# A change to a kernel

A Trainium2 kernel in Tile for eight cores. Each change is traced through the code before it is run; then its result is given, and at the end why.

## The inputs

From the reference program:

~~~python
kernel_name = 'mk_sandwich_d1_jaxref_r4_60825c'
~~~

The reference program's inputs, by name, type and shape, before any split over the cores:

~~~text
L0_attn_hidden_states: bfloat16 [4, 1024, 512]
L0_attn_Wq: bfloat16 [2048, 512]
L0_attn_bq: bfloat16 [2048]
L0_attn_Wk: bfloat16 [512, 512]
L0_attn_bk: bfloat16 [512]
L0_attn_Wv: bfloat16 [512, 512]
L0_attn_bv: bfloat16 [512]
L0_attn_Wo: bfloat16 [512, 2048]
L0_ffn_gate_w: bfloat16 [32, 512]
L0_ffn_bias_corr: bfloat16 [32]
L0_ffn_up_w: bfloat16 [32, 256, 512]
L0_ffn_down_w: bfloat16 [32, 512, 256]
L0_ffn_shared_up_w: bfloat16 [1024, 512]
L0_ffn_shared_down_w: bfloat16 [512, 1024]
~~~

## The kernel

This version passes the check below.

~~~python
import contextlib
import numpy as np
import concourse.bass as bass
import concourse.tile as tile
from concourse import mybir
from concourse.libnrt import PhysicalAddress, get_dma_mask_from_physical, logical_to_physical_core_id
F = mybir.dt.float32
B = mybir.dt.bfloat16
U32 = mybir.dt.uint32
A = mybir.AluOpType
AF = mybir.ActivationFunctionType
X = mybir.AxisListType.X
PSUM = bass.MemoryType.PSUM
POOL = mybir.EngineType.Pool
GROUPS = [list(range(8))]
PAD = -(2.0 ** 99)
HIT = -(2.0 ** 100)
def input_shard_spec():
    c8 = ("core_a", "core_b", "hbm")
    return {
        "L0_attn_hidden_states": (("core_a", "core_b"), "hbm", None),
        "L0_attn_Wq": (c8, None),
        "L0_attn_Wo": (None, c8),
        "L0_ffn_up_w": (c8, None, None),
        "L0_ffn_down_w": (c8, None, None),
        "L0_ffn_shared_up_w": (c8, None),
        "L0_ffn_shared_down_w": (None, c8),
    }
def _phys(arm, rank):
    return logical_to_physical_core_id(arm.logical - arm.logical % 8 + rank)
def _mask(arm, src, dst):
    return get_dma_mask_from_physical(_phys(arm, src), _phys(arm, dst))
def _send(cc, arm, dst_rank, out_ap, in_ap, sem, **kw):
    pa = PhysicalAddress.from_phys(_phys(arm, dst_rank))
    cc.remote_dma(out_ap, in_ap, remote_sem=sem, pid=pa.pnc, routing_id=pa.rid,
                  dma_engine_mask=_mask(arm, arm.logical % 8, dst_rank), **kw)
def _constants():
    p = np.arange(128)
    e, rt = p // 32, p % 32
    c = {}
    c["ident"] = np.eye(128)
    c["tri"] = (p[:, None] <= p[None, :])
    same = e[:, None] == e[None, :]
    c["pre"] = same & (rt[:, None] < rt[None, :])
    c["inc"] = same & (rt[:, None] <= rt[None, :])
    c["iota"] = np.tile(np.arange(256)[None, :], (128, 1))
    c["row"] = 128 * rt[:, None]
    cb = np.concatenate([np.asarray(v, np.float32) for v in c.values()], 1)
    cols, off = {}, 0
    for k, v in c.items():
        cols[k] = (off, v.shape[1])
        off += v.shape[1]
    f = {}
    f["slot"] = p[:, None] + 128 * np.arange(2)[None, :]
    f["trash"] = 3968.0 + p[:, None] + 128 * (np.arange(8)[None, :] % 2)
    cf = np.concatenate([np.asarray(v, np.float32) for v in f.values()], 1)
    off = 0
    for k, v in f.items():
        cols[k] = (off, v.shape[1])
        off += v.shape[1]
    return cb, cf, cols
def kernel(tc, ins, outs):
    import ml_dtypes
    nc = tc.nc
    V = nc.vector
    i = {k[3:]: v[tuple(slice(None) for _ in v.shape)] for k, v in ins.items()}
    out = outs[0][:, :, :]
    xin = i["attn_hidden_states"]
    cb_, cf_, ccol = _constants()
    ctb = nc.inline_tensor(cb_.astype(ml_dtypes.bfloat16), name="ctb")
    ctf = nc.inline_tensor(cf_, name="ctf")
    xg = nc.dram_tensor("xg", [4096, 512], B)
    dense = nc.dram_tensor("dense", [4096 + 256, 512], B)
    with contextlib.ExitStack() as st:
        sb = st.enter_context(tc.tile_pool(name="sb", bufs=1))
        wk = st.enter_context(tc.tile_pool(name="wk", bufs=2))
        ps = st.enter_context(tc.tile_pool(name="ps", bufs=1, space=PSUM))
        def trp():
            return ps.tile([128, 8, 128], B, name="tr", tag="mm", bufs=4)
        def mmp(shape):
            return ps.tile(shape, F, name="mm", tag="mm", bufs=4)
        def pair(which):
            return ps.tile([128, 2, 512], F, name="pr" + which, tag="pr" + which)
        def after(dma, ins):
            tc.add_manual_dep(dma.ins, ins.ins.name,
                              mybir.DependencyInfo(mybir.DependencyClass.Sync, mybir.DependencyReason.DATA),
                              reason="the send takes the DMA engines first")
        def transpose8(blocks, dst, eng):
            tp = trp()
            for n, b_ in enumerate(blocks):
                nc.tensor.transpose(tp[:, n, :], b_, ident)
            n = len(blocks)
            src = tp[:, 0:n, :]
            if len(dst.shape) == 4:
                src = src.rearrange("p (b c) f -> p b c f", b=dst.shape[1])
            if eng == "a":
                nc.scalar.copy(dst, src)
            else:
                V.tensor_copy(dst, src)
        x = sb.tile([128, 4, 512], B, name="x")
        cst = sb.tile([128, cb_.shape[1]], B, name="cst")
        csf = sb.tile([128, cf_.shape[1]], F, name="csf")
        early = sb.tile([128, 16384], B, name="early", tag="FIN")
        def part_of(o, cnt, pat=None, **kw):
            ap = early[:, o:o + cnt]
            return ap.rearrange(pat, **kw) if pat else ap
        xnT = part_of(0, 2048, "p (a f) -> p a f", a=4)
        wkvn = part_of(2048, 4096, "p (n b f) -> p n b f", n=2, b=4)
        wkv = part_of(6144, 4096, "p (n c f) -> p n c f", n=2, c=4)
        wqs = part_of(10240, 1024)
        won = part_of(11264, 1024, "p (a f) -> p a f", a=4)
        sun = part_of(12288, 512)
        sdn = part_of(12800, 512, "p (a f) -> p a f", a=4)
        wqn = part_of(13312, 1024, "p (a f) -> p a f", a=2)
        xT = part_of(14336, 2048, "p (t a f) -> p t a f", t=4, a=4)
        eun = sb.tile([128, 4, 2, 512], B, name="eun", tag="HS")
        edn = sb.tile([128, 4, 4, 256], B, name="edn", tag="YE")
        ld = nc.sync.dma_start
        la = nc.scalar.dma_start
        ld(out=cst[:, 0:128], in_=ctb[:, 0:128])
        nc.scalar.preload_act_table_set("natural_log_exp_and_others")
        for n, name in enumerate(("attn_Wk", "attn_Wv")):
            for b2 in range(2):
                nc.gpsimd.dma_start(out=wkvn[:, n, 2 * b2:2 * b2 + 2, :], in_=i[name].rearrange("(b p) c -> p b c", p=128)[:, 2 * b2:2 * b2 + 2, :])
        brow = sb.tile([2, 1024], B, name="brow")
        V.memset(brow[:, 0:512], 1.0)
        for t in range(4):
            ld(out=x[:, t, :], in_=xin[0, t * 128:(t + 1) * 128, :])
            if t < 2:
                ld(out=brow[0:1, t * 512:t * 512 + 512], in_=i["attn_bk" if t == 0 else "attn_bv"].unsqueeze(0))
        ld(out=wqn, in_=i["attn_Wq"].rearrange("(h p) c -> p h c", p=128))
        gwn = sb.tile([32, 512], B, name="gwn")
        la(out=gwn[:], in_=i["ffn_gate_w"])
        bqn = sb.tile([16, 128], B, name="bqn")
        gbr = sb.tile([1, 32], B, name="gbr")
        ld(out=won, in_=i["attn_Wo"].rearrange("(o p) e -> p o e", p=128))
        ld(out=sun, in_=i["ffn_shared_up_w"])
        ld(out=sdn, in_=i["ffn_shared_down_w"].rearrange("(o p) e -> p o e", p=128))
        nc.gpsimd.dma_start(out=bqn[:], in_=i["attn_bq"].rearrange("(h d) -> h d", d=128))
        nc.gpsimd.dma_start(out=gbr[:], in_=i["ffn_bias_corr"].unsqueeze(0))
        ld(out=cst[:, 128:], in_=ctb[:, 128:])
        ld(out=csf[:], in_=ctf[:])
        zero = sb.tile([128, 544], B, name="zero")
        nc.gpsimd.memset(zero[:], 0.0)
        def C(name):
            o, n = ccol[name]
            return (csf if name in ("slot", "trash") else cst)[:, o:o + n]
        ident = C("ident")
        iota = C("iota")
        ones = sb.tile([128, 128], B, name="ones")
        V.memset(ones[:], 1.0)
        wu = sb.tile([128, 512], B, name="wu")
        V.memset(wu[:], 0.0)
        def const(v, name):
            t_ = sb.tile([128, 1], F, name=name)
            V.memset(t_[:], v)
            return t_
        eps5, eps6, neg1, one = const(1e-5, "eps5"), const(1e-6, "eps6"), const(-1.0, "neg1"), const(1.0, "one")
        def ln_stats(src, name, mv=None):
            srcs = src if isinstance(src, list) else [src]
            s6 = wk.tile([128, 2, 6], F, name=name + "6", tag="s6")
            for k, part_ in enumerate(srcs):
                V.bn_stats(s6[:, k, :], part_)
            if mv is None:
                mv = wk.tile([128, 2], F, name=name + "mv", tag="mv")[:]
            V.bn_aggr(mv, s6[:, 0:len(srcs), :])
            rs = wk.tile([128, 1], F, name=name + "rs", tag="rs", bufs=4)
            nc.scalar.activation(rs[:], mv[:, 1:2], AF.Ln, bias=eps5[:])
            nc.scalar.activation(rs[:], rs[:], AF.Exp, scale=-0.5)
            return mv, rs
        st.enter_context(tc.manual_schedule(engines={mybir.EngineType.PE, mybir.EngineType.Activation, mybir.EngineType.DVE, POOL}))
        xn = sb.tile([128, 4, 512], B, name="xn", tag="N")
        mvx = sb.tile([128, 4, 2], F, name="mvx")
        big = sb.tile([128, 16384], B, name="big", tag="BIG")
        sqT = big[:, 0:8192].rearrange("p (h f) -> p h f", h=16)
        wqT = big[:, 8192:16384].rearrange("p (h c f) -> p h c f", h=16, c=4)
        wqd = big[:, 8192:16384].rearrange("p (r f) -> p r f", r=8)
        def xn_turn(t, eng):
            transpose8([xn[:, t, cc * 128:cc * 128 + 128] for cc in range(4)], xnT[:, :, t * 128:t * 128 + 128], eng)
        def wkv_turn(n, b2, eng):
            transpose8([wkvn[:, n, 2 * b2 + b, cc * 128:cc * 128 + 128] for b in range(2) for cc in range(4)],
                       wkv[:, n, :, b2 * 256:b2 * 256 + 256].rearrange("p c (b f) -> p b c f", b=2), eng)
        def warm(n):
            wp = pair("n")
            for _ in range(n):
                nc.tensor.matmul(wp[:, 0, :], lhsT=ones[:], rhs=wu[:], start=True, stop=True)
        def ln1(t):
            _, rs = ln_stats(x[:, t, :], f"l1{t}", mvx[:, t, :])
            return lambda: V.tensor_scalar(xn[:, t, :], x[:, t, :], mvx[:, t, 0:1], rs[:], A.subtract, A.mult)
        warm(6)
        turn = [ln1(0)]
        wkv_turn(0, 0, "v")
        turn[0]()
        wkv_turn(0, 1, "a")
        xn_turn(0, "a")
        turn = [ln1(1)]
        wkv_turn(1, 0, "v")
        turn[0]()
        bvb = sb.tile([128, 4, 128], F, name="bvb")
        def own_wq():
            transpose8([wqn[:, h, cc * 128:cc * 128 + 128] for h in range(2) for cc in range(4)],
                       wqs.rearrange("p (h f) -> p h f", f=128), "a")
            with tc.collective(replica_groups=GROUPS, shared_outs=[wqd], sems=1, stream="wq") as cc_:
                (s0,) = cc_.sems
                inc = cc_.remote_dma_broadcast_einops(wqd, wqs, remote_sem=s0, repeat="R p f -> S p R f")
                wq_sent = cc_.last_trigger
                cc_.wait_inc(s0, inc, acquire=[wqd])
            after(ld(out=eun[:], in_=i["ffn_up_w"].rearrange("e (h p) d -> p e h d", p=128)), wq_sent)
            after(ld(out=edn[:], in_=i["ffn_down_w"].rearrange("e (o p) h -> p e o h", p=128)), wq_sent)
        gwT = sb.tile([128, 4, 32], B, name="gwT")
        bq = sb.tile([128, 16], F, name="bq")
        bq1 = sb.tile([128, 16], F, name="bq1")
        def small_turns():
            gwp = ps.tile([128, 8, 128], B, name="gwp", tag="prn")
            for cc in range(4):
                nc.tensor.transpose(gwp[:, cc, 0:32], gwn[:, cc * 128:cc * 128 + 128], ident[0:32, 0:32])
            V.tensor_copy(gwT[:], gwp[:, 0:4, 0:32])
            bqp = ps.tile([128, 8, 128], B, name="bqp", tag="pra")
            nc.tensor.transpose(bqp[:, 0, 0:16], bqn[:], ident[0:16, 0:16])
            V.tensor_copy(bq[:], bqp[:, 0, 0:16])
            V.tensor_scalar(bq1[:], bq[:], 1.0, None, A.add)
        wonp = sb.tile([128, 2, 4, 128], B, name="wonp")
        def wkvT(n, cc):
            return wkv[:, n, cc, :]
        sk = sb.tile([128, 4, 512], B, name="sk", tag="S")
        vx = sb.tile([128, 4, 4, 129], B, name="vx", tag="T")
        nc.gpsimd.memset(vx[:, :, :, 128:129], 1.0)
        for t in range(4):
            kp = mmp([128, 512])
            for cc in range(4):
                nc.tensor.matmul(kp[:], lhsT=xnT[:, cc, t * 128:t * 128 + 128], rhs=wkvT(0, cc), start=cc == 0, stop=False)
            nc.tensor.matmul(kp[:], lhsT=ones[0:2, :], rhs=brow[:, 0:512], start=False, stop=True)
            ek = wk.tile([128, 512], B, name="ek", tag="em")
            nc.scalar.activation(ek[:], kp[:], AF.Exp, bias=neg1[:])
            V.scalar_tensor_tensor(out=sk[:, t, :], in0=ek[:], scalar=1.0, in1=kp[:], op0=A.min, op1=A.max)
            if t == 0:
                wkv_turn(1, 1, "a")
                xn_turn(1, "v")
                bvp = mmp([128, 512])
                nc.tensor.matmul(bvp[:], lhsT=ones[0:1, :], rhs=brow[0:1, 512:1024], start=True, stop=True)
                nc.scalar.copy(bvb[:].rearrange("p g e -> p (g e)"), bvp[:])
                own_wq()
                turn = [ln1(2), ln1(3)]
            elif t < 3:
                xn_turn(t + 1, "a")
            if t == 1:
                small_turns()
            vp = mmp([128, 512])
            for cc in range(4):
                nc.tensor.matmul(vp[:], lhsT=xnT[:, cc, t * 128:t * 128 + 128], rhs=wkvT(1, cc), start=cc == 0, stop=cc == 3)
            V.tensor_tensor(vx[:, t, :, 0:128], vp[:].rearrange("p (g e) -> p g e", g=4), bvb[:], A.add)
            if t == 0:
                turn[0]()
                turn[1]()
        for a in range(2):
            for hh in range(2):
                for c in range(2):
                    nc.gpsimd.tensor_copy(wonp[:, a, :, 64 * c + 32 * hh:64 * c + 32 * hh + 32],
                                          won[:, :, 128 * hh + 64 * a + 32 * c:128 * hh + 64 * a + 32 * c + 32])
        def woT(h):
            return wst[:, h // 2, (h % 2) * 512:(h % 2) * 512 + 512]
        def wg(h):
            return wst[:, h // 2, 1024 + (h % 2) * 64:1024 + (h % 2) * 64 + 64]
        def suT(hb, cc):
            return sst[:, hb, cc * 128:cc * 128 + 128]
        def sdT(hb):
            return sst[:, hb, 512:1024]
        kv = sb.tile([128, 4, 129], B, name="kv")
        ksb = sb.tile([128, 4, 32], B, name="ksb")
        def qhead(h):
            qp = mmp([128, 512])
            for cc in range(4):
                nc.tensor.matmul(qp[:], lhsT=wqT[:, h, cc, :], rhs=xnT[:, cc, :], start=cc == 0, stop=cc == 3)
            eq = wk.tile([128, 512], B, name="eq", tag="eq", bufs=3)
            nc.scalar.activation(eq[:], qp[:], AF.Exp, bias=bq[:, h:h + 1])
            em = wk.tile([128, 512], B, name="em", tag="em")
            V.tensor_scalar(em[:], eq[:], 1.0, None, A.min)
            V.scalar_tensor_tensor(out=sqT[:, h, :], in0=qp[:], scalar=bq1[:, h:h + 1], in1=em[:], op0=A.add, op1=A.max)
        rr = {}
        def norm(j):
            np_ = pair("n")[:, 0, :]
            for q4 in range(4):
                nc.tensor.matmul(np_[32 * q4:32 * q4 + 32, :], lhsT=ksb[:, j // 2, :], rhs=sqT[:, 2 * j + q4 % 2, :],
                                 start=True, stop=True, tile_position=(0, 32 * q4))
            r = rr[j] = wk.tile([128, 512], F, name="r", tag="r")
            nc.scalar.activation(r[:], np_, AF.Ln, bias=eps6[:])
            nc.scalar.activation(r[:], r[:], AF.Exp, scale=-1.0)
        def attend(j):
            ap_ = pair("a")
            for a in range(2):
                for q4 in range(4):
                    c0 = 64 * a + 32 * (q4 // 2)
                    nc.tensor.matmul(ap_[32 * q4:32 * q4 + 32, a, :], lhsT=kv[:, j // 2, c0:c0 + 32], rhs=sqT[:, 2 * j + q4 % 2, :],
                                     start=True, stop=True, tile_position=(0, 32 * q4))
            V.tensor_tensor(sqT[:, 2 * j:2 * j + 2, :], ap_[:], rr[j][:].unsqueeze(1).broadcast_to([128, 2, 512]), A.mult)
        zps = {}
        def proj(t, heads=range(16)):
            if t not in zps:
                if t == 0:
                    zps[t] = mmp([128, 512])[:], mmp([128, 64])[:]
                elif t == 3:
                    zps[t] = pair("a")[:, 0, :], mmp([128, 64])[:]
                else:
                    both = pair("na"[t % 2])
                    zps[t] = both[:, 0, :], both[:, 1, 0:64]
            z, lz = zps[t]
            for h in heads:
                at = sqT[:, h, t * 128:t * 128 + 128]
                nc.tensor.matmul(z, lhsT=at, rhs=woT(h), start=h == 0, stop=h == 15)
                if t < 3:
                    nc.tensor.matmul(lz, lhsT=at, rhs=wg(h), start=h == 0, stop=h == 15)
            if t == 3:
                for h in heads:
                    nc.tensor.matmul(lz, lhsT=sqT[:, h, t * 128:t * 128 + 128], rhs=wg(h), start=h == 0, stop=h == 15)
        gbg = sb.tile([128, 2, 32], F, name="gbg")
        gb, ngs = gbg[:, 0, :], gbg[:, 1, :]
        lx = sb.tile([128, 4, 32], F, name="lx")
        def gate_terms():
            gbp = mmp([128, 2, 32])
            nc.tensor.matmul(gbp[:, 0, :], lhsT=ones[0:1, :], rhs=gbr[:], start=True, stop=True)
            for cc in range(4):
                nc.tensor.matmul(gbp[:, 1, :], lhsT=ones[:], rhs=gwT[:, cc, :], start=cc == 0, stop=cc == 3)
            V.tensor_copy(gb, gbp[:, 0, :])
            V.tensor_scalar(ngs, gbp[:, 1, :], -1.0, None, A.mult)
            lxp = mmp([128, 4, 32])
            for t in range(4):
                for cc in range(4):
                    nc.tensor.matmul(lxp[:, t, :], lhsT=xT[:, t, cc, :], rhs=gwT[:, cc, :], start=cc == 0, stop=cc == 3)
            V.tensor_copy(lx[:], lxp[:])
        qhead(0)
        qhead(1)
        kvs = sb.tile([128, 516], B, name="kvs")
        for g2 in range(2):
            kvp = mmp([128, 2, 129])
            for gg in range(2):
                g = g2 * 2 + gg
                for t in range(4):
                    nc.tensor.matmul(kvp[:, gg, :], lhsT=sk[:, t, g * 128:g * 128 + 128], rhs=vx[:, t, g, :], start=t == 0, stop=t == 3)
            if g2:
                V.tensor_copy(kvs[:, g2 * 258:g2 * 258 + 258], kvp[:].rearrange("p g e -> p (g e)"))
            else:
                nc.scalar.copy(kvs[:, g2 * 258:g2 * 258 + 258], kvp[:].rearrange("p g e -> p (g e)"))
        kvr = sb.tile([128, 516], B, name="kvr")
        with tc.collective(replica_groups=GROUPS, shared_outs=[kvr[:]], sems=1, stream="kv") as cc_:
            (s0,) = cc_.sems
            for arm in tc.SwitchCoreId([POOL], n=128):
                r_ = arm.logical % 8
                _send(cc_, arm, r_ ^ 1, kvr[:], kvs[:], s0)
                cc_.wait_inc(s0, _mask(arm, r_ ^ 1, r_).bit_count(), acquire=[kvr[:]])
        wst = sb.tile([128, 8, 1152], B, name="wst", tag="WO")
        sst = sb.tile([128, 8, 1024], B, name="sst")
        wos = sb.tile([128, 1152], B, name="wos")
        sos = sb.tile([128, 1024], B, name="sos")
        transpose8([wonp[:, h, ob, :] for h in range(2) for ob in range(4)],
                   wos[:, 0:1024].rearrange("p (h f) -> p h f", f=128), "v")
        transpose8([sun[:, cc * 128:cc * 128 + 128] for cc in range(4)] + [sdn[:, ob, :] for ob in range(4)],
                   sos[:].rearrange("p (h f) -> p h f", f=128), "a")
        wgp = mmp([128, 2, 32])
        for h in range(2):
            for ob in range(4):
                nc.tensor.matmul(wgp[:, h, :], lhsT=wonp[:, h, ob, :], rhs=gwT[:, ob, :], start=ob == 0, stop=ob == 3)
        wgo = wos[:, 1024:1152].rearrange("p (h a f) -> p h a f", h=2, a=2)
        V.tensor_copy(wgo[:, :, 0, :], wgp[:])
        V.tensor_tensor(wgo[:, :, 1, :], wgp[:], wgo[:, :, 0, :], A.subtract)
        with tc.collective(replica_groups=GROUPS, shared_outs=[wst[:]], sems=1, stream="wo") as cc_:
            (s0,) = cc_.sems
            inc = cc_.remote_dma_broadcast_einops(wst[:], wos[:], remote_sem=s0, repeat="R p f -> S p R f")
            cc_.wait_inc(s0, inc, acquire=[wst[:]])
        with tc.collective(replica_groups=GROUPS, shared_outs=[sst[:]], sems=1, stream="sh") as cc_:
            (s0,) = cc_.sems
            inc = cc_.remote_dma_broadcast_einops(sst[:], sos[:], remote_sem=s0, repeat="R p f -> S p R f")
            wo_sent = cc_.last_trigger
            cc_.wait_inc(s0, inc, acquire=[sst[:]])
        dflat = dense[:, :].rearrange("(a b) c -> a (b c)", b=34).rearrange("a (n f) -> a n f", n=32)
        for n in range(4):
            after(ld(out=dflat[:, 8 * n:8 * n + 8, :], in_=zero[:].unsqueeze(1).broadcast_to([128, 8, 544])), wo_sent)
        for j in range(8):
            if j == 1:
                V.tensor_tensor(kv[:].rearrange("p g e -> p (g e)"), kvs[:], kvr[:], A.add)
                V.tensor_copy(ksb[:], kv[:, :, 128:129].broadcast_to([128, 4, 32]))
            if j > 0:
                qhead(2 * j)
                qhead(2 * j + 1)
            if j > 1:
                attend(j - 2)
            if j > 0:
                norm(j - 1)
        for t in (0, 2):
            transpose8([x[:, t + k, cc * 128:cc * 128 + 128] for k in range(2) for cc in range(4)],
                       xT[:, t:t + 2].rearrange("p t a f -> p (t a) f"), "a")
        proj(0, range(0, 4))
        attend(6)
        norm(7)
        gate_terms()
        proj(0, range(4, 10))
        attend(7)
        proj(0, range(10, 14))
        x1 = sb.tile([128, 4, 512], F, name="x1")
        x1n = sb.tile([128, 4, 512], B, name="x1n", tag="S")
        x1T = sb.tile([128, 4, 512], B, name="x1T", tag="T")
        mall = sb.tile([128, 32, 4], B, name="mall")
        wall = sb.tile([128, 32, 4], B, name="wall")
        gsp = sb.tile([128, 4, 12], F, name="gsp")
        mkp = sb.tile([128, 4, 36], F, name="mkp")
        m8 = sb.tile([128, 2, 4, 8], F, name="m8")
        nc.gpsimd.memset(gsp[:], PAD)
        nc.gpsimd.memset(mkp[:], PAD)
        nc.gpsimd.memset(mkp[:, :, 32:33], HIT)
        scp = sb.tile([128, 4, 33], F, name="scp")
        nc.gpsimd.memset(scp[:, :, 32:33], 1e-20)
        cs = sb.tile([128, 4], F, name="cs")
        xgp = xg[:, :].rearrange("(r t p) c -> t r p c", r=8, t=4)
        def norms(t):
            zp, lz = zps[t]
            u = x1[:, t, :]
            s6 = wk.tile([128, 6], F, name=f"s6{t}", tag="s6")
            V.bn_stats(s6[:], zp)
            yield
            mv = wk.tile([128, 2], F, name=f"mv{t}", tag="mva")
            V.bn_aggr(mv[:], s6[:])
            rs = wk.tile([128, 1], F, name=f"rsa{t}", tag="rsa")
            nc.scalar.activation(rs[:], mv[:, 1:2], AF.Ln, bias=eps5[:])
            nc.scalar.activation(rs[:], rs[:], AF.Exp, scale=-0.5)
            yield
            V.scalar_tensor_tensor(out=u, in0=zp, scalar=rs[:], in1=x[:, t, :], op0=A.mult, op1=A.add)
            V.tensor_tensor(cs[:, t:t + 1], mv[:, 0:1], rs[:], A.mult)
            yield
            nmu = wk.tile([128, 1], F, name="nmu", tag="nmu")
            V.scalar_tensor_tensor(out=nmu[:], in0=cs[:, t:t + 1], scalar=-1.0, in1=mvx[:, t, 0:1], op0=A.mult, op1=A.subtract)
            sq = wk.tile([128, 512], B, name="sq", tag="eq", bufs=3)
            rs2 = wk.tile([128, 1], F, name=f"rsb{t}", tag="rsb")
            nc.scalar.activation(sq[:], u, AF.Square, bias=nmu[:], accum_out=rs2[:])
            nc.scalar.activation(rs2[:], rs2[:], AF.Ln, scale=1.0 / 512, bias=eps5[:])
            nc.scalar.activation(rs2[:], rs2[:], AF.Exp, scale=-0.5)
            lg = wk.tile([128, 32], F, name="lg", tag="lg")
            V.scalar_tensor_tensor(out=lg[:], in0=lz[:, 0:32], scalar=rs[:], in1=lx[:, t, :], op0=A.mult, op1=A.add)
            yield
            V.scalar_tensor_tensor(out=lg[:], in0=lz[:, 32:64], scalar=rs[:], in1=lg[:], op0=A.mult, op1=A.add)
            yield
            V.scalar_tensor_tensor(out=lg[:], in0=ngs, scalar=nmu[:], in1=lg[:], op0=A.mult, op1=A.subtract)
            sc = scp[:, t, 0:32]
            nc.scalar.activation(sc, lg[:], AF.Exp, scale=rs2[:])
            nc.scalar.activation(sc, sc, AF.Ln, bias=one[:])
            nc.scalar.activation(sc, sc, AF.Exp, scale=-1.0)
            yield
            nr = wk.tile([128, 1], F, name="nr", tag="nr")
            V.tensor_tensor(nr[:], nmu[:], rs2[:], A.mult)
            nc.scalar.activation(x1n[:, t, :], u, AF.Identity, scale=rs2[:], bias=nr[:])
            yield
        def route(t0):
            tt = slice(t0, t0 + 2)
            sc = scp[:, tt, 0:32]
            scc = wk.tile([128, 2, 32], F, name="scc", tag="scc")
            V.tensor_tensor(scc[:], sc, gb.unsqueeze(1).broadcast_to([128, 2, 32]), A.add)
            yield
            v4 = scc[:].rearrange("p t (g k) -> p (t g) k", k=4)
            mx = wk.tile([128, 16, 2], F, name="mx", tag="mx")
            sm = wk.tile([128, 16, 2], F, name="sm", tag="sm")
            V.tensor_tensor(mx[:], v4[:, :, 0:2], v4[:, :, 2:4], A.max)
            V.tensor_tensor(sm[:], v4[:, :, 0:2], v4[:, :, 2:4], A.add)
            yield
            ga = wk.tile([128, 16], F, name="ga", tag="ga")
            gm = wk.tile([128, 16], F, name="gm", tag="gm")
            V.tensor_tensor(ga[:], mx[:, :, 0], mx[:, :, 1], A.add)
            V.tensor_tensor(gm[:], sm[:, :, 0], sm[:, :, 1], A.max)
            yield
            V.tensor_tensor(gsp[:, tt, 0:8], ga[:].rearrange("p (t g) -> p t g", g=8), gm[:].rearrange("p (t g) -> p t g", g=8), A.max)
            yield
            for t in (t0, t0 + 1):
                V.max(m8[:, 0, t, :], gsp[:, t, :])
            yield
            V.memset(m8[:, 0, tt, 4:8], PAD)
            yield
            gr = wk.tile([128, 2, 12], F, name="gr", tag="gr")
            for t in (t0, t0 + 1):
                V.match_replace(gr[:, t - t0, :], m8[:, 0, t, :], gsp[:, t, :], HIT)
            yield
            for t in (t0, t0 + 1):
                V.scalar_tensor_tensor(out=mkp[:, t, 0:32].rearrange("p (g k) -> p g k", k=4),
                                       in0=gr[:, t - t0, 0:8].unsqueeze(2).broadcast_to([128, 8, 4]), scalar=HIT,
                                       in1=v4[:, 8 * (t - t0):8 * (t - t0) + 8], op0=A.is_equal, op1=A.mult)
            yield
            for t in (t0, t0 + 1):
                V.max(m8[:, 1, t, :], mkp[:, t, :])
            yield
            V.memset(m8[:, 1, tt, 4:8], PAD)
            yield
            mr = wk.tile([128, 2, 36], F, name="mr", tag="mr")
            for t in (t0, t0 + 1):
                V.match_replace(mr[:, t - t0, :], m8[:, 1, t, :], mkp[:, t, :], HIT)
            yield
            w = wk.tile([128, 2, 33], F, name="w", tag="w")
            ss = wk.tile([128, 2, 2], F, name="ss", tag="ss")
            for t in (t0, t0 + 1):
                V.scalar_tensor_tensor(out=w[:, t - t0, :], in0=mr[:, t - t0, 0:33], scalar=HIT, in1=scp[:, t, :],
                                       op0=A.is_equal, op1=A.mult, accum_out=ss[:, t - t0, 0:1])
            V.tensor_scalar(mall[:, :, tt], mr[:, :, 0:32].rearrange("p t e -> p e t"), HIT, None, A.is_equal)
            yield
            V.reciprocal(ss[:, :, 1], ss[:, :, 0])
            yield
            V.scalar_tensor_tensor(out=wall[:, :, tt].rearrange("p e t -> p t e"), in0=w[:, :, 0:32], scalar=2.5,
                                   in1=ss[:, :, 1:2].broadcast_to([128, 2, 32]), op0=A.mult, op1=A.mult)
            yield
        def together(*gens):
            gens = list(gens)
            while gens:
                for g in list(gens):
                    if next(g, gens) is gens:
                        gens.remove(g)
        def zipped(first, second):
            for _ in first:
                next(second, None)
        def spread(cc_, a):
            inc = cc_.remote_dma_broadcast_einops(xgp[a], x1n[:, a, :], remote_sem=cc_.sems[a], repeat="R p f -> S R p f", exact_deps=True)
            cc_.wait_inc(cc_.sems[a], inc, acquire=[xgp[a]])
        euT = sb.tile([128, 4, 2, 4, 128], B, name="euT")
        edT = sb.tile([128, 4, 2, 512], B, name="edT")
        xx = sb.tile([128, 8192], B, name="xx", tag="WO")
        xe = xx[:, 0:4096].rearrange("p (s f) -> p s f", s=8)
        xeT = xx[:, 4096:8192].rearrange("p (e c f) -> p e c f", e=4, c=4)
        hs = sb.tile([128, 8, 512], B, name="hs")
        def blocks(n, bank=None, tile_=None):
            e = n // 2
            tp = tile_ or (ps.tile([128, 8, 128], B, name="tr" + bank, tag="pr" + bank) if bank else trp())
            if n % 2 == 0:
                src = [eun[:, e, hb, cc * 128:cc * 128 + 128] for hb in range(2) for cc in range(4)]
                dst = euT[:, e, :, :, :].rearrange("p h c f -> p (h c) f")
            else:
                src = [edn[:, e, ob, hb * 128:hb * 128 + 128] for hb in range(2) for ob in range(4)]
                dst = edT[:, e, :, :].rearrange("p h (o f) -> p (h o) f", f=128)
            for k, b_ in enumerate(src):
                nc.tensor.transpose(tp[:, k, :], b_, ident)
            return lambda copy=nc.scalar.copy: copy(dst, tp[:, 0:8, :])
        def x1_turn(t, k):
            tp = trp()
            for c8 in range(4 * k):
                nc.tensor.transpose(tp[:, c8, :], x1n[:, t + c8 // 4, c8 % 4 * 128:c8 % 4 * 128 + 128], ident)
            return lambda: nc.scalar.copy(x1T[:, :, t * 128:(t + k) * 128].rearrange("p c (t f) -> p t c f", t=k),
                                          tp[:, 0:4 * k, :].rearrange("p (t c) f -> p t c f", t=k))
        def squared_relu(dst, h, half=False):
            rl = wk.tile([128, 256 if half else 512], B, name="rl", tag="em")
            nc.scalar.activation(rl[:], h, AF.Relu)
            V.scalar_tensor_tensor(out=dst, in0=h, scalar=0.0, in1=rl[:], op0=A.max, op1=A.mult)
        def share_up(hb, on_act=False, between=None):
            up = mmp([128, 512])
            for cc in range(4):
                if cc == 2 and between:
                    between()
                nc.tensor.matmul(up[:], lhsT=suT(hb, cc), rhs=x1T[:, cc, :], start=cc == 0, stop=cc == 3)
            def done():
                if on_act:
                    rl = wk.tile([128, 512], F, name="rl2", tag="r")
                    nc.scalar.activation(rl[:], up[:], AF.Relu)
                    nc.scalar.activation(hs[:, hb, :], rl[:], AF.Square)
                else:
                    squared_relu(hs[:, hb, :], up[:])
            return done
        with tc.collective(replica_groups=GROUPS, shared_outs=[xg[:, :]], sems=4, stream="xg") as cc_:
            proj(0, range(14, 16))
            proj(1)
            together(norms(0))
            spread(cc_, 0)
            proj(2)
            together(norms(1))
            spread(cc_, 1)
            r01 = route(0)
            proj(3)
            zipped(norms(2), r01)
            spread(cc_, 2)
            cp_ = [blocks(0)]
            early_turns = [x1_turn(0, 2), x1_turn(2, 1)]
            cp_.append(blocks(1))
            for k, _ in enumerate(norms(3)):
                next(r01, None)
                if k == 6:
                    for done in early_turns:
                        done()
            spread(cc_, 3)
            x1_turn(3, 1)()
        cp_ += [blocks(2, "n"), blocks(3, "a")]
        r23 = route(2)
        for done in cp_[0:3]:
            done()
        together(r01, r23)
        cwp = mmp([128, 2, 128])
        nc.tensor.matmul(cwp[:, 0, :], lhsT=mall[:].rearrange("p e t -> p (e t)"), rhs=C("tri"), start=True, stop=True)
        nc.tensor.matmul(cwp[:, 1, :], lhsT=wall[:].rearrange("p e t -> p (e t)"), rhs=ident, start=True, stop=True)
        cw = sb.tile([128, 2, 128], B, name="cw")
        V.tensor_copy(cw[:], cwp[:])
        win = sb.tile([128, 2, 128], B, name="win")
        with tc.collective(replica_groups=GROUPS, shared_outs=[win[:]], sems=1, stream="wt") as cc_:
            (s0,) = cc_.sems
            inc = cc_.remote_dma_broadcast_einops(win[:].rearrange("p a f -> p (a f)"), cw[:].rearrange("p a f -> p (a f)"), remote_sem=s0,
                                                  rearrange="R (S e t) f -> S (e R t) f", sizes=dict(e=4, t=4))
            cc_.wait_inc(s0, inc, acquire=[win[:]])
        cp_[3](V.tensor_copy)
        sup = share_up(0, True)
        cin, wsl = win[:, 0, :], win[:, 1, :]
        cpp = mmp([128, 2])
        nc.tensor.matmul(cpp[:, 0:1], lhsT=C("pre"), rhs=cin[:, 127:128], start=True, stop=True)
        nc.tensor.matmul(cpp[:, 1:2], lhsT=C("inc"), rhs=cin[:, 127:128], start=True, stop=True)
        cpi = sb.tile([128, 2], F, name="cpi")
        V.tensor_copy(cpi[:], cpp[:])
        oa = sb.tile([128, 256], B, name="oa")
        oh = sb.tile([128, 256], B, name="oh")
        cpb = sb.tile([128, 128], B, name="cpb")
        nc.scalar.activation(cpb[:], ones[:], AF.Copy, scale=cpi[:, 0:1])
        V.tensor_scalar(oa[:], iota, cpi[:, 1:2], None, A.is_ge)
        V.scalar_tensor_tensor(out=oh[:], in0=iota, scalar=cpi[:, 0:1], in1=oa[:], op0=A.is_ge, op1=A.subtract)
        sup()
        blocks(4, "n")()
        il = sb.tile([128, 8], F, name="il")
        gidx = sb.tile([128, 8], U32, name="gidx")
        def ohs(s):
            e, hf = s // 2, s % 2
            return oh[32 * e:32 * e + 32, hf * 128:hf * 128 + 128], slice(32 * e, 32 * e + 32)
        part = sb.tile([128, 4, 8, 512], B, name="part", tag="BIG")
        dv = dense[0:4096, :].rearrange("(s t p) c -> t s p c", s=8, t=4)
        fin = early[:].rearrange("p (r f) -> p r f", r=8)
        rs_block = contextlib.ExitStack()
        rs = rs_block.enter_context(tc.collective(replica_groups=GROUPS, shared_outs=[part[:], fin[:, 1:8, :]], sems=11, stream="rs"))
        def gather(e):
            for s in (2 * e, 2 * e + 1):
                nc.gpsimd.indirect_dma_start(out=xe[:, s, :], out_offset=None, in_=xg[:, :],
                                             in_offset=bass.IndirectOffsetOnAxis(ap=gidx[:, s:s + 1], axis=0))
        for e in range(4):
            if e == 1:
                cp_ = [blocks(5, "a")]
            if e == 2:
                sup = share_up(1, True)
                cp_[0]()
                sup()
            gp = mmp([128, 2, 129])
            for hf in range(2):
                l_, pr = ohs(2 * e + hf)
                tp_ = (pr.start, 0)
                nc.tensor.matmul(gp[:, hf, 0:128], lhsT=l_, rhs=cin[pr, :], start=True, stop=False, tile_position=tp_)
                nc.tensor.matmul(gp[:, hf, 0:128], lhsT=l_, rhs=cpb[pr, :], start=False, stop=True, tile_position=tp_)
                nc.tensor.matmul(gp[:, hf, 128:129], lhsT=l_, rhs=C("row")[pr, :], start=True, stop=True, tile_position=tp_)
            for hf in range(2):
                s = 2 * e + hf
                j1 = wk.tile([128, 128], B, name="j1", tag="j1")
                V.tensor_scalar(j1[:], gp[:, hf, 0:128], C("slot")[:, hf:hf + 1], 0.0, A.is_le, A.add, accum_out=il[:, s:s + 1])
            s2 = slice(2 * e, 2 * e + 2)
            V.tensor_tensor(gidx[:, s2], il[:, s2], gp[:, :, 128], A.add)
            if e < 3:
                gather(e)
        gqs = [pair("n"), pair("a")]
        def gq(s):
            return gqs[s // 4][:, s // 2 % 2, s % 2 * 128:s % 2 * 128 + 128]
        for s in range(8):
            l_, pr = ohs(s)
            nc.tensor.matmul(gq(s), lhsT=l_, rhs=wsl[pr, :], start=True, stop=True, tile_position=(pr.start, 0))
        ws = sb.tile([128, 8], F, name="ws")
        inv = sb.tile([128, 8], F, name="inv")
        sidx = sb.tile([128, 8], U32, name="sidx")
        def weights(e):
            for s in (2 * e, 2 * e + 1):
                j2 = wk.tile([128, 128], F, name="j2", tag="j2")
                V.scalar_tensor_tensor(out=j2[:], in0=iota[:, 0:128], scalar=il[:, s:s + 1], in1=gq(s), op0=A.is_equal, op1=A.mult, accum_out=ws[:, s:s + 1])
        ht = sb.tile([128, 4, 2, 256], B, name="ht", tag="N")
        ye = sb.tile([128, 8, 512], B, name="ye", tag="YE")
        def fetch(e):
            for hf in range(2):
                transpose8([xe[:, e * 2 + hf, cc * 128:cc * 128 + 128] for cc in range(4)],
                           xeT[:, e, :, hf * 128:hf * 128 + 128], "va"[hf])
        def up_e(e):
            if e:
                hp = mmp([128, 2, 256])
                for hb in range(2):
                    for cc in range(4):
                        nc.tensor.matmul(hp[:, hb, :], lhsT=euT[:, e, hb, cc, :], rhs=xeT[:, e, cc, :], start=cc == 0, stop=cc == 3)
                squared_relu(ht[:, e, :, :].rearrange("p h f -> p (h f)"), hp[:].rearrange("p h f -> p (h f)"))
                return
            hps = []
            for hf in range(2):
                hp = mmp([128, 2, 128])
                for hb in range(2):
                    for cc in range(4):
                        nc.tensor.matmul(hp[:, hb, :], lhsT=euT[:, e, hb, cc, :], rhs=xeT[:, e, cc, hf * 128:hf * 128 + 128], start=cc == 0, stop=cc == 3)
                hps.append(hp)
            for hf in range(2):
                rl = wk.tile([128, 2, 128], B, name="rl", tag="em")
                nc.scalar.activation(rl[:], hps[hf][:], AF.Relu)
                V.scalar_tensor_tensor(out=ht[:, e, :, hf * 128:hf * 128 + 128], in0=hps[hf][:], scalar=0.0, in1=rl[:], op0=A.max, op1=A.mult)
        def down_e(e):
            if e == 0:
                yps = [mmp([128, 512])[:] for _ in range(2)]
            else:
                yp = pair("na"[e % 2])
                yps = [yp[:, hf, :] for hf in range(2)]
            first = None
            for hf in range(2):
                for hb in range(2):
                    nc.tensor.matmul(yps[hf], lhsT=ht[:, e, hb, hf * 128:hf * 128 + 128], rhs=edT[:, e, hb, :], start=hb == 0, stop=hb == 1)
            for hf in range(2):
                s = e * 2 + hf
                if hf:
                    V.tensor_scalar(ye[:, s, :], yps[hf], ws[:, s:s + 1], None, A.mult)
                else:
                    nc.scalar.activation(ye[:, s, :], yps[hf], AF.Copy, scale=ws[:, s:s + 1])
                sc_ = nc.gpsimd.indirect_dma_start(out=dense[:, :], out_offset=bass.IndirectOffsetOnAxis(ap=sidx[:, s:s + 1], axis=0),
                                                   in_=ye[:, s, :], in_offset=None, compute_op=A.add)
                if hf:
                    tc.declare_no_dep(sc_.ins, first.ins, reason="the two halves of an expert hold different tokens")
                first = sc_
        blocks(6)()
        blocks(7)()
        fetch(0)
        weights(0)
        V.tensor_scalar(inv[:], il[:], 128.0, None, A.is_ge)
        V.tensor_tensor(inv[:], inv[:], C("trash"), A.mult)
        V.tensor_tensor(sidx[:], inv[:], gidx[:], A.add)
        up_e(0)
        fetch(1)
        down_e(0)
        gather(3)
        sup = share_up(2)
        up_e(1)
        for e in range(1, 4):
            weights(e)
        sup()
        sup = share_up(3)
        fetch(2)
        down_e(1)
        sup()
        up_e(2)
        sup = share_up(4)
        fetch(3)
        down_e(2)
        sup()
        up_e(3)
        for t in range(4):
            V.tensor_scalar(x1[:, t, :], x1[:, t, :], cs[:, t:t + 1], None, A.subtract)
        sup = share_up(5)
        down_e(3)
        sup()
        for hb in range(6, 8):
            share_up(hb)()
        sps = []
        def share_down(t, hbs=range(8)):
            if hbs[0] == 0:
                if t == 0:
                    sps.append([pair(w)[:, 0, 0:256] for w in "na"])
                elif t == 3:
                    sps.append([mmp([128, 256])[:] for _ in range(2)])
                else:
                    whole = mmp([128, 512])
                    sps.append([whole[:, 0:256], whole[:, 256:512], whole[:]])
            for hb in hbs:
                if t in (0, 3):
                    for k in range(2):
                        nc.tensor.matmul(sps[t][k], lhsT=hs[:, hb, t * 128:t * 128 + 128], rhs=sdT(hb)[:, k * 256:k * 256 + 256], start=hb == 0, stop=False)
                else:
                    nc.tensor.matmul(sps[t][2], lhsT=hs[:, hb, t * 128:t * 128 + 128], rhs=sdT(hb), start=hb == 0, stop=False)
        for t in range(3):
            share_down(t)
        def piece(a):
            inc = rs.remote_dma_broadcast_einops(part[:, a], dv[a], remote_sem=rs.sems[a], rearrange="R S p f -> S p R f", local_sem=rs.sems[8])
            rs.wait_inc(rs.sems[a], inc, acquire=[part[:, a]])
        for a in range(3):
            piece(a)
        ov = out.rearrange("b s c -> (b s) c").rearrange("(r t p) c -> t p r c", t=4, p=128)
        def give(arm, t, done):
            cols = slice(t * 512, t * 512 + 512)
            _send(rs, arm, 0, fin[:, arm.logical % 8, cols], fin[:, 0, cols], rs.sems[4 + t], local_sem=done)
        for t in range(4):
            if t in (1, 2):
                share_down(3, range(4 * t - 4, 4 * t))
            sp = sps[t]
            halved = t in (0, 3)
            for k, dst in enumerate(sp[0:2] if halved else sp[2:3]):
                for r_ in range(8):
                    nc.tensor.matmul(dst, lhsT=ident, rhs=part[:, t, r_, k * 256:k * 256 + 256] if halved else part[:, t, r_, :], start=False, stop=r_ == 7)
            mv, rsf = ln_stats(sp[0:2] if halved else sp[2], f"l4{t}")
            nm = wk.tile([128, 1], F, name="nm", tag="nm")
            za = wk.tile([128, 256], F, name="za", tag="r")[:]
            zb = wk.tile([128, 256], F, name="zb", tag="zb")[:]
            mid, end = t * 512 + 256, t * 512 + 512
            nc.scalar.activation(zb, sp[1], AF.Copy, scale=rsf[:])
            V.scalar_tensor_tensor(out=nm[:], in0=mv[:, 0:1], scalar=-1.0, in1=rsf[:], op0=A.mult, op1=A.mult)
            V.scalar_tensor_tensor(out=za, in0=sp[0], scalar=rsf[:], in1=x1[:, t, 0:256], op0=A.mult, op1=A.add)
            nc.scalar.activation(fin[:, 0, t * 512:mid], za, AF.Identity, bias=nm[:])
            V.scalar_tensor_tensor(out=fin[:, 0, mid:end], in0=zb, scalar=nm[:], in1=x1[:, t, 256:512], op0=A.add, op1=A.add)
            if t == 0:
                for arm in tc.SwitchCoreId([POOL], n=128):
                    if arm.logical % 8:
                        give(arm, 0, rs.sems[9])
                piece(3)
        for arm in tc.SwitchCoreId([POOL], n=128):
            r_ = arm.logical % 8
            if r_:
                for t in range(1, 4):
                    give(arm, t, rs.sems[10])
                n = _mask(arm, r_, 0).bit_count()
                rs.wait_inc(rs.sems[9], n, acquire_for_writing=[fin[:, 0, 0:512]], block_collective=True)
                rs.wait_inc(rs.sems[10], 3 * n, acquire_for_writing=[fin[:, 0, 512:2048]], block_collective=True)
            else:
                rs.wait_entry_barrier(synchronizes=[fin[:, 1:8, :]])
                for t in range(4):
                    rs.wait_inc(rs.sems[4 + t], sum(_mask(arm, k, 0).bit_count() for k in range(1, 8)), acquire=[fin[:, 1:8, t * 512:t * 512 + 512]])
                for t in range(4):
                    nc.gpsimd.dma_start(out=ov[t][:, 0, :], in_=fin[:, 0, t * 512:t * 512 + 512])
        for arm in tc.SwitchCoreId([mybir.EngineType.SP], n=128):
            if arm.logical % 8 == 0:
                for t in range(4):
                    nc.sync.dma_start(out=ov[t][:, 1:8, :], in_=fin[:, 1:8, t * 512:t * 512 + 512])
        rs.wait_inc(rs.sems[8], 4 * nc.gpsimd.remote_dma_broadcast_local_sem_inc, acquire_for_writing=[dense[:, :]], block_collective=True)
        rs_block.close()
~~~

## The check

Each version is built for the chip and then run in the instruction-level simulator with its race detector on. The run must end, and the outputs must be finite and agree with the reference within bounds. A version can fail by a data race, a semaphore race, a deadlock, NaN or inf, wrong values, a read of memory that it has not written, or a refusal by the build. The simulator fills memory that was never written with NaN and refuses most reads of bytes that still belong to an earlier tile. Tile gives a tile its slot at its first write; tiles of one tag take their slots in the order in which the code first writes them, while other ready work may be reordered; a deadlock over slots is found when the kernel is built.

## Change 1, to the kernel above

~~~diff
--- before.py
+++ after.py
@@ -684,7 +684,7 @@
                 nc.scalar.activation(rl[:], hps[hf][:], AF.Relu)
                 V.scalar_tensor_tensor(out=ht[:, e, :, hf * 128:hf * 128 + 128], in0=hps[hf][:], scalar=0.0, in1=rl[:], op0=A.max, op1=A.mult)
         def down_e(e):
-            if e == 0:
+            if e < 2:
                 yps = [mmp([128, 512])[:] for _ in range(2)]
             else:
                 yp = pair("na"[e % 2])
@@ -715,14 +715,13 @@
         fetch(1)
         down_e(0)
         gather(3)
+        weights(1)
+        up_e(1)
         sup = share_up(2)
-        up_e(1)
-        for e in range(1, 4):
-            weights(e)
-        sup()
-        sup = share_up(3)
+        weights(2)
+        down_e(1)
+        weights(3)
         fetch(2)
-        down_e(1)
         sup()
         up_e(2)
         sup = share_up(4)
~~~

### Trace

1. The diff, hunk by hunk.
   - `if e < 2:` in `down_e`: expert 1's two outputs move from the pair tile `"a"` to two `mmp([128, 512])` tiles, tag `mm`, `bufs=4`, one 2 KiB bank each.
   - Schedule hunk: `weights(1)` and `up_e(1)` now come before `share_up(2)`. `weights(2)`, `down_e(1)`, `weights(3)`, `fetch(2)` follow, then one `sup()`. The lines `sup()` and `sup = share_up(3)` go. Touched: `ws`, `ht`, `ye`, `hs`, tags `mm`, `prn`, `pra`.

2. Are the `ws` columns ready? `down_e(1)` reads `ws[:, 2:3]` and `ws[:, 3:4]`. `weights(1)` loops over s = 2, 3 and writes both earlier. `down_e(2)` and `down_e(3)` come after `weights(2)` and `weights(3)`. `il` is complete after the routing loop. The operands are ready.

3. Do the pair banks still hold weights when overwritten? `gq(s)` is in `gqs[s // 4]`: s 0-3 in `"n"`, 4-7 in `"a"`. The next users are `down_e(2)` on `"n"` and `down_e(3)` on `"a"`, both after `weights(3)`. Tile orders the slot release against those reads, so this closes.

4. Can four `mm` slots deadlock? `down_e(0)` takes y0, y1, and its scalings are already issued. `up_e(1)` takes hp, read at once by `squared_relu`. `share_up(2)` takes up2, held until `sup()`. `down_e(1)` takes two more, so at most hp, up2, y2, y3 are live.
   - `fetch(2)` needs two transpose tiles before `sup()`. The first can use hp's slot, whose readers precede it. The second can use y2's or y3's, whose readers precede it too.
   - If slots rotated strictly, the second would land on up2, whose readers come after the transpose's own copy. The passing code tests this: the `blocks(0)` tile stays held until `cp_[0]()`, while later `mm` tiles, including `x1_turn(3, 1)`, are written and copied first. Any freed slot therefore serves, and no cycle is shown.

5. Are the new outputs legal? `mmp([128, 512])` in float32 is 2048 bytes, exactly one bank. The VectorE `tensor_scalar` and ScalarE `activation` each read one PSUM tensor and write SBUF `ye`. The scatter still reads `ye[:, s, :]` after the scaling. This closes.

6. Which `hs` blocks are written now? `hs = sb.tile([128, 8, 512], B, name="hs")` has eight blocks.
   - hb 0: `share_up(0, True)`, then `sup()` after `cpb`.
   - hb 1: `share_up(1, True)` in the routing loop at e == 2, then `sup()`.
   - hb 2: `share_up(2)`, closed by the `sup()` after `fetch(2)`.
   - hb 4: `share_up(4)` after `up_e(2)`, closed after `down_e(2)`.
   - hb 5: `share_up(5)`, closed after `down_e(3)`.
   - hb 6, 7: `for hb in range(6, 8)`.
   - hb 3: the only call was `sup = share_up(3)`, and the diff deletes it. The retained `sup()` belongs to block 2.

7. Does anything else write `hs[:, 3, :]`? `hs` has no explicit tag, so only its own name claims its slot in a `bufs=1` pool. There is no memset or DMA into it. Its only writers are the two branches of `done()` in `share_up`, indexed by `hb`. Block 3 stays unwritten.

8. Is block 3 read? `share_down(t, hbs=range(8))` runs for t = 0, 1, 2. At t = 0, hb = 3 it issues a matmul with `lhsT=hs[:, hb, t * 128:t * 128 + 128]`, which is `hs[:, 3, 0:128]`. The middle trip t = 1 reads columns 128-255. For t = 3, the call with `range(0, 4)` reads columns 384-511. All are never-written bytes, filled with NaN by the simulator. The products accumulate into `sps`, and would pass through `ln_stats` to `fin`. No branch skips the read.

9. Weighing. The slot, bank and weight questions close. The missing block 3 is certain on every schedule, and is first met at the t = 0, hb = 3 matmul, before any result leaves. The forecast is a failure as a read of memory never written; if that read is let through, the same fault appears as NaN in the partial sums.

Verdict before the run: it reads memory that it has not written, or goes out of bounds (chance of passing: 2 in 100).

### Result

The version read memory that it had not written, or went out of bounds.

~~~text
concourse.bass_interp.WorkerFailure: Worker process crashed during simulation: 1 (exit code 1), 2 (exit code 1), 3 (exit code 1), 4 (exit code 1), 5 (exit code 1), 6 (exit code 1), 7 (exit code 1), 8 (exit code 1)
Worker 1 raised RuntimeError: Attempt to read data for sbuf tensor hs_1093 (id: 108) accessed memory that's uninitialized
(The other workers' errors are in this exception's `raised`, and on stderr.)
~~~

## Trying a fix

Step 7 already found this: the tensor `hs_1093` in the message is the tile `hs`, and block `hs[:, 3, :]` has no writer since the change deleted `sup = share_up(3)`. A repair must compute block 3 before `share_down(0)` reads it. After the `sup()` of block 2, no shared block is pending.

~~~diff
--- before.py
+++ after.py
@@ -724,4 +724,5 @@
         fetch(2)
         sup()
+        share_up(3)()
         up_e(2)
         sup = share_up(4)
~~~

All eight `hs` blocks now have a writer before `share_down(0)`. The added call takes one `mm` slot, and its Relu and product are issued at once, so it holds nothing over `up_e(2)`. Every earlier `mm` tile has its readers issued before it. The remaining risk is the change's own order: `fetch(2)` needs two slots while block 2 is held, which free slots cover. A pass is likely. Chance of passing: 92 in 100.

The patched version passed the check.

The run confirms that writing block 3 removes the fault, and it shows no second one; the patched version was not run on a chip. The patch cures the fault and leaves the rest of the change in place. It gives up the split between the matmuls of block 3 and their reads, since `share_up(3)()` issues both together. The loop `for hb in range(6, 8)` is another place for the missing call.

## Why change 1 failed

The rule comes from the message: an SBUF read by a matmul must find bytes that were written. In the passing kernel the deleted `sup = share_up(3)`, with the `sup()` after `down_e(1)`, kept it for block 3. A run on a chip would be wrong too (not run): the code would multiply whatever bytes lay there by `sdT(3)` into the shared sum.

The trace in hindsight. The forecast was right, and steps 6 to 8 decided it. Step 4 rested on an inference about slot reuse, "Any freed slot therefore serves", drawn from the passing code. This run reached simulation, so the build found no deadlock over slots, and the patched version passes with the same `mm` order around `down_e(1)` and `fetch(2)`. That pass also supports steps 2, 3 and 5 in the simulator. The trace named no second fault; its NaN ending was a conditional form of the same one.

To carry over. When a change reorders or drops calls that each fill one indexed block of a tile, list the indices still written and compare them with the range the later loop reads.
